# A change to a kernel

A Trainium2 kernel in raw Bass. Each change is traced through the code before it is run; then its result is given, and at the end why.

## The inputs

From the reference program:

~~~python
kernel_name = 'mk_adaln_attn_ffn_d1_seqx_r4_608ff7'
~~~

The reference program's inputs, by name, type and shape:

~~~text
x: float32 [64, 64, 512]
itok_B_0_7: int32 [64]
itok_B_0_6: int32 [64]
L0_cond_weights: float32 [8, 64, 64]
L0_attn_Wq: float32 [512, 2048]
L0_attn_Wk: float32 [512, 2048]
L0_attn_Wv: float32 [512, 2048]
L0_attn_Wb: float32 [512, 16]
L0_attn_bb: float32 [16]
L0_attn_Wg: float32 [512, 2048]
L0_attn_Wo: float32 [2048, 512]
L0_attn_qconv_w: float32 [2048, 4]
L0_attn_qconv_b: float32 [2048]
L0_attn_kconv_w: float32 [2048, 4]
L0_attn_kconv_b: float32 [2048]
L0_attn_qn_w: float32 [128]
L0_attn_qn_b: float32 [128]
L0_attn_kn_w: float32 [128]
L0_attn_kn_b: float32 [128]
L0_cond2_W: float32 [512, 512]
L0_cond2_A: float32 [8, 16, 512]
L0_cond2_Bm: float32 [8, 512, 16]
L0_cond2_scalings: float32 [8]
L0_ffn_weight: float32 [512, 512]
L0_ffn_bias: float32 [512]
~~~

## The kernel

This version passes the check below. Parts that the changes do not touch are left out, as marked.

~~~python
from contextlib import ExitStack
import concourse.bass as bass
from concourse import mybir
F32 = mybir.dt.float32
F32R = mybir.dt.float32r
BF16 = mybir.dt.bfloat16
I32 = mybir.dt.int32
ALU = mybir.AluOpType
ACT = mybir.ActivationFunctionType
AX = mybir.AxisListType
P = 128
LN_EPS = 1e-5
FFN_EPS = 1e-8
QB = 127.0
ROUND = 1.5 * 2.0**23
SPLIT_ORDER = [("o", 0), ("o", 1), ("o", 2), ("o", 3), ("q", 1), ("k", 1), ("g", 1), ("v", 0), ("v", 1),
# ... lines 17 to 23 stand in the diff
    H = Wb.shape[1]
    DK = Wq.shape[1] // H
    KC = D // P
    TOK = B * L
    GROUP = 1024
    HALF = 512
    GROUPS = TOK // GROUP
    TILES = GROUP // P
    HT = HALF // P
    ROWS = GROUP // L
    HROWS = HALF // L
    SET = 4
    SETS = H // SET
    UNITS = SET * 2
# ... lines 38 to 45 left out
               for n, w in (("q", Wq), ("k", Wk), ("g", Wg))}
    wv_parts = Wv.rearrange("(k p) (s c) -> s k p c", p=P, s=SETS)
# ... lines 48 to 53 stand in the diff
            return ctx.enter_context(nc.sbuf_tensor(name, shape, dt))
        def bank(name):
# ... lines 56 to 60 left out
        og_hi, og_lo = sb("og_hi", [P, SET, GROUP], F32R), sb("og_lo", [P, SET, GROUP], F32R)
        acc = sb("acc", [P, TILES, D])
        w_hi = {n: sb(f"w{n}_hi", [P, KC, P], F32R) for n in "qkg"}
        w_lo = {n: sb(f"w{n}_lo", [P, KC, P], F32R) for n in "qkg"}
# ... lines 65 to 72 stand in the diff
        ident_bf = sb("ident_bf", [P, P], BF16)
# ... lines 74 to 80 stand in the diff
        bb_col = sb("bb_col", [H, 1])
        ad_scale = sb("ad_scale", [P, B])
        subj_row = sb("subj_row", [1, B], I32)
        cond_pair = sb("cond_pair", [P, TILES, P])
        beta_tok = sb("beta_tok", [P, TILES, H])
# ... lines 86 to 127 stand in the diff
            return (g * SETS + s) * n + (k + begins_at.get(name, 0))
        def of_group(name, g, n, k):
            return g * n + (k + begins_at.get(name, 0))
# ... lines 131 to 150 left out
            eng.sem_inc(S["passed"], 1)
# ... lines 152 to 156 left out
        def _(sp):
# ... lines 158 to 167 left out
            for i, (cw, cb) in enumerate(((qconv_w, qconv_b), (kconv_w, kconv_b))):
                for s in range(SETS):
                    sp.dma_start(conv_tab[:, s, i, :, 0:4], cw.rearrange("(s j p) t -> s p j t", s=SETS, p=P)[s]
                                 ).then_inc(S["setup_in"], 16)
                    sp.dma_start(conv_tab[:, s, i, :, 4:5], cb.rearrange("(s j p o) -> s p j o", s=SETS, p=P, o=1)[s]
                                 ).then_inc(S["setup_in"], 16)
            for n, w, b in (("q", qn_w, qn_b), ("k", kn_w, kn_b)):
# ... lines 175 to 181 stand in the diff
            sp.dma_start(v[:, 3, 64:65], scalings.rearrange("(n o u) -> n o u", o=1, u=1).broadcast_to([NAD, RANK, 1])
                         ).then_inc(S["setup_in"], 16)
            sp.wait_ge(S["setup_ev"], 4)
            for t in range(KC):
                sp.dma_start(w2t_rows[t * P:(t + 1) * P, :], og_src[:, t, :]).then_inc(S["w2t_out"], 16)
            sp.wait_ge(S["setup_act"], 4)
# ... lines 188 to 198 stand in the diff
                sp.dma_start(raw_slot(name, c), set_src(name, j, 0)).then_inc(S[f"raw_in{c % RAW_SLOTS}"], 16)
            with sp.Fori(0, GROUPS) as g:
                sp.wait_ge(S["pv"], of_set("pv", g, 0, UNITS, 0))
# ... lines 202 to 211 left out
                for u in range(2):
                    sp.wait_ge(S["keep_done"], of_group("keep_done", g, 4, 2 * u + 2))
                    sp.dma_start(keep_rows[:, bass.ds(g * GROUP + u * HALF, HALF)], r["qk"[u]][0:H, :]
                                 ).then_inc(S["keep_out"], 16)
                with sp.Fori(0, SETS) as s:
                    nxt = (s + 1) % SETS
# ... lines 218 to 223 stand in the diff
                    load_keep(0)
                    load_keep(1)
                    for c, (name, j) in enumerate(SPLIT_ORDER):
                        if c in (4, 7, 9, 12, 14, 16):
                            load_keep({4: 2, 7: 3, 9: 4, 12: 5, 14: 6, 16: 7}[c])
                        ahead = name == "v" or j == 0 and name in "qkg"
                        sp.wait_ge(S["w_split"], block_no(g, s, c - RAW_SLOTS + 1))
                        sp.dma_start(raw_slot(name, NFIRST + c), set_src(name, j, nxt if ahead else s)
                                     ).then_inc(S[f"raw_in{(NFIRST + c) % RAW_SLOTS}"], 16)
                for c in range(KC):
# ... lines 234 to 239 stand in the diff
            for i in range(2):
                sp.wait_ge(S[f"out_done{i}"], 16 * GROUPS * TILES // 2)
        @block.gpsimd
        def _(pool):
# ... lines 244 to 270 left out
            with pool.Fori(0, GROUPS) as g:
                with pool.Fori(0, SETS) as s:
# ... lines 273 to 278 left out
                    def split_next(first, last):
                        for c in range(first, last):
# ... lines 281 to 286 left out
                            else:
                                used = 2 * j if j else UNITS
# ... lines 289 to 294 stand in the diff
                            nc.gpsimd.tensor_scalar(r[x_][:], r[x_][:], ln[x_][:, 2:3], ln[x_][:, 1:2],
                                                    ALU.mult, ALU.add).then_inc(S[f"aff_{x_}"], 1)
# ... lines 297 to 315 stand in the diff
                    split("o", c, block_no(g, SETS, c + 1), NFIRST + c, slot_loads(g, SETS, c))
                for i in range(TILES):
                    pool.wait_ge(S["scaled"], of_group("scaled", g, TILES, i + 1))
                    t = gt[i % 2]
                    nc.gpsimd.tensor_tensor(t[:], t[:], bias_b[:], ALU.add).then_inc(S["out_ready"], 1)
                    pool.wait_ge(S["out_ready"], of_group("out_ready", g, TILES, i + 1))
                    nc.gpsimd.tensor_tensor(t[:], t[:], acc[:, i, :], ALU.add).then_inc(S["bias_added"], 1)
        @block.vector
        def _(dve):
            raise_own(dve, "dve")
            count = [0]
            def step(ins):
                count[0] += 1
                ins.then_inc(S["setup_dve"], 1)
                dve.wait_ge(S["setup_dve"], count[0])
# ... lines 331 to 352 left out
            for t in range(KC):
                f = acc[:, KC + t, :]
                step(V.tensor_scalar(f, f, st[:, 6, t:t + 1], ROUND, ALU.mult, ALU.add))
            for t in range(KC):
# ... lines 357 to 371 stand in the diff
            dve.wait_ge(S["setup_pe"], 10)
            for t in range(KC):
                V.tensor_copy(tern[:, :, t * P:(t + 1) * P],
                              h_banks[t][:].bitcast(BF16)[:, 0:D].rearrange("p (k c) -> p k c", k=KC)
# ... lines 376 to 378 left out
            with dve.Fori(0, GROUPS) as g:
# ... lines 380 to 383 left out
                for u in range(2):
                    dve.wait_ge(S["beta_done"], of_group("beta_done", g, 2, u + 1))
                    row = r["qk"[u]][0:H, :]
                    V.tensor_scalar(row, y["qk"[u]][0:H, :], -1.0, 1.0, ALU.mult, ALU.add).then_inc(S["keep_done"], 1)
                    dve.wait_ge(S["keep_done"], of_group("keep_done", g, 4, 2 * u + 1))
                    V.memset(rows8(row)[:, :, 0:1], 0.0).then_inc(S["keep_done"], 1)
                dve.wait_ge(S["beta_t"], of_group("beta_t", g, 1, 1))
                V.tensor_copy(beta_tok[:].rearrange("p i h -> p (i h)"), m0[:, 0:TILES * H]).then_inc(S["beta_tok_done"], 1)
                with dve.Fori(0, SETS) as s:
# ... lines 393 to 407 stand in the diff
                        yy, pp = rows8(y[x_][:]), rows8(pj[x_][:])
                        for k in range(1, 4):
# ... lines 410 to 418 left out
                    def evacuate_v(i):
                        dve.wait_ge(S["v_mm"], of_set("v_mm", g, s, TILES, i + 1))
                        if i == 0:
                            dve.wait_ge(S["pv"], of_set("pv", g, s, UNITS, 0))
                            dve.wait_ge(S["beta_tok_done"], of_group("beta_tok_done", g, 1, 1))
                        bt = beta_tok[:, i, bass.ds(s * SET, SET)].rearrange("p (h o) -> p h o", o=1).broadcast_to([P, SET, P])
                        V.tensor_tensor(v[:, i, :].rearrange("p (h c) -> p h c", h=SET),
                                        gen[i % 2][:].rearrange("p (h c) -> p h c", h=SET), bt, ALU.mult
                                        ).then_inc(S["v_ev"], 1)
                    def weigh(n):
                        dve.wait_ge(S["scores"], of_set("scores", g, s, UNITS, n + 1))
# ... lines 430 to 436 stand in the diff
                        dve.wait_ge(S["gated"], of_set("gated", g, s, UNITS, n + 1))
                        V.tensor_tensor(t[:], m1[:], t[:], ALU.mult).then_inc(S["og_done"], 1)
                        dve.wait_ge(S["og_done"], of_set("og_done", g, s, UNITS, n + 1))
                        V.tensor_copy(hi, t[:]).then_inc(S["oghi_done"], 1)
                        dve.wait_ge(S["oghi_done"], of_set("oghi_done", g, s, UNITS, n + 1))
                        V.tensor_tensor(lo, t[:], hi.bitcast(F32), ALU.subtract).then_inc(S["oglo_done"], 1)
                    def scan(n):
                        dve.wait_ge(S[f"keep_in{n % 2}"], of_set(f"keep_in{n % 2}", g, s, UNITS // 2 * 16, 16 * (n // 2 + 1)))
                        dve.wait_ge(S["pv"], of_set("pv", g, s, UNITS, n))
                        V.tensor_tensor_scan(decay[:], keep[:, n % 2, :], ident4[:].rearrange("p a b -> p (a b)"),
                                             0.0, ALU.mult, ALU.add).then_inc(S["scanned"], 1)
                    def accumulate(i):
                        dve.wait_ge(S["o_mm"], of_set("o_mm", g, s, TILES, i + 1))
                        if i == 0:
                            dve.wait_ge(S["acc_in"], of_group("acc_in", g, 16 * TILES, 16 * TILES))
# ... lines 452 to 459 stand in the diff
                        silu_lo("k", n)
# ... lines 461 to 473 stand in the diff
                    for i in range(HT, TILES):
                        accumulate(i)
# ... lines 476 to 491 left out
                def quantize(u):
# ... lines 493 to 515 left out
                    for i in range(HT):
                        no = HT * u + i
                        a = r["q"] if i % 2 else r["k"]
                        V.tensor_scalar(a[:], h_banks[i][:], st[:, 7, i:i + 1], QB, ALU.mult, ALU.min).then_inc(S["qa"], 1)
                        dve.wait_ge(S["qa"], of_group("qa", g, TILES, no + 1))
                        V.tensor_scalar(a[:], a[:], -QB, ROUND, ALU.max, ALU.add).then_inc(S["qb"], 1)
# ... lines 522 to 537 stand in the diff
                quantize(0)
                scale_out(0)
# ... lines 540 to 543 left out
        def _(act):
            raise_own(act, "act")
            A = nc.scalar
# ... lines 547 to 550 left out
            with act.Fori(0, GROUPS) as g:
# ... lines 552 to 555 left out
                for u in range(2):
                    act.wait_ge(S["z_mm"], of_group("z_mm", g, 2, u + 1))
                    A.activation(y["qk"[u]][0:H, :], h_banks[2 + u][0:H, :], ACT.Sigmoid, bias=bb_col[:]
                                 ).then_inc(S["beta_done"], 1)
                with act.Fori(0, SETS) as s:
# ... lines 561 to 577 stand in the diff
                                     bias=conv[:, i, j, 4:5]).then_inc(S[f"tap0_{x_}"], 1)
                    def silus(x_, n):
                        act.wait_ge(S[f"tap_{x_}"], of_set(f"tap_{x_}", g, s, UNITS * 3, 3 * n + 3))
                        A.activation(s_hi[x_][:], y[x_][:], ACT.Silu).then_inc(S[f"shi_{x_}"], 1)
                        act.wait_ge(S[f"shi_{x_}"], of_set(f"shi_{x_}", g, s, UNITS, n + 1))
# ... lines 583 to 604 stand in the diff
                    for i in range(HT * u, HT * u + HT):
                        act.wait_ge(S["x2_t"], of_group("x2_t", g, TILES, i + 1))
                        A.activation(og_hi[:, :, i * P:(i + 1) * P], gen[i % 2][:].rearrange("p (k c) -> p k c", k=KC),
# ... lines 608 to 619 left out
                def turned(u):
                    for i in range(HT):
                        no = HT * u + i
# ... lines 623 to 630 stand in the diff
                turned(0)
                row_stats(1)
                turned(1)
        @block.tensor
        def _(pe):
            raise_own(pe, "pe")
            T = nc.tensor
            def three(psum, pairs, start=True, stop=True):
                last = None
                for n, (lh, ll, rh, rl) in enumerate(pairs):
                    for m, (a, b) in enumerate(((lh, rh), (lh, rl), (ll, rh))):
                        last = T.matmul(psum, a, b, start=start and n == 0 and m == 0,
                                        stop=stop and n == len(pairs) - 1 and m == 2)
                return last
            pe.wait_ge(S["setup_in"], 16 * SETUP_LOADS)
            pe.wait_ge(S["setup_dve"], 7)
            for k in range(KC):
# ... lines 648 to 651 left out
                for t in range(KC):
                    mm = T.transpose(gen[k % 2][:, t * P:(t + 1) * P], acc[:, t, k * P:(k + 1) * P], ident[:])
                mm.then_inc(S["setup_pe"], 1)
            for k in range(KC):
                mm = T.transpose(m0[:, k * P:(k + 1) * P], v[:, 0, k * P:(k + 1) * P], ident[:])
            mm.then_inc(S["setup_pe"], 1)
            for k in range(KC):
                mm = T.transpose(m1[:, k * P:(k + 1) * P], v[:, 1, k * P:(k + 1) * P], ident[:])
# ... lines 660 to 666 stand in the diff
                mm.then_inc(S["setup_pe"], 1)
            pe.wait_ge(S["setup_ev"], 8)
            pe.wait_ge(S["setup_dve"], SETUP_DVE)
            with pe.Fori(0, GROUPS) as g:
                pe.wait_ge(S["cond_in"], of_group("cond_in", g, 16 * ROWS, 16 * ROWS))
                pe.wait_ge(S["xqt_ev"], of_group("xqt_ev", g, TILES, 0))
                for i in range(TILES):
# ... lines 674 to 676 left out
                    for k in range(KC):
                        mm = T.matmul(gen[i % 2][:, k * P:(k + 1) * P], v[:, i, k * P:(k + 1) * P],
# ... lines 679 to 686 left out
                for u in range(2):
# ... lines 688 to 691 left out
                    for i in range(HT):
                        no = HT * u + i
                        mm = T.transpose(m0[:, no * H:(no + 1) * H], y["qk"[u]][0:H, i * P:(i + 1) * P],
                                         ident[0:H, 0:H])
                mm.then_inc(S["beta_t"], 1)
                with pe.Fori(0, SETS) as s:
                    def variance(n):
# ... lines 699 to 709 stand in the diff
                            c = SPLIT_ORDER.index((x_, j)) + 1 if j else {"q": -2, "k": -1, "g": 0}[x_]
                            pe.wait_ge(S["w_split"], block_no(g, s, c))
                        if x_ == "q":
                            pe.wait_ge(S["gated"], of_set("gated", g, s, UNITS, n))
                        elif x_ == "k":
                            pe.wait_ge(S["tap_k"], of_set("tap_k", g, s, UNITS * 3, 3 * n))
                        else:
                            pe.wait_ge(S["tap_q"], of_set("tap_q", g, s, UNITS * 3, 3 * n + 3))
                        three(pj[x_][:], [(w_hi[x_][:, k, :], w_lo[x_][:, k, :], ht_hi[:, k, cols], ht_lo[:, k, cols])
                                          for k in range(KC)]).then_inc(S[f"proj_{x_}"], 1)
                    def values(i):
                        if i == 0:
                            pe.wait_ge(S["w_split"], block_no(g, s, -3))
                        if i < 2:
                            pe.wait_ge(S["acc_done"], of_set("acc_done", g, s, TILES, 0))
                        else:
                            pe.wait_ge(S["v_ev"], of_set("v_ev", g, s, TILES, i - 1))
                        cols = slice(i * P, (i + 1) * P)
                        three(gen[i % 2][:], [(ht_hi[:, k, cols], ht_lo[:, k, cols], w_hi["v"][:, k, :], w_lo["v"][:, k, :])
# ... lines 729 to 735 stand in the diff
                        T.matmul(cen[x_][:], center[:], s_lo[x_][:], start=False, stop=True).then_inc(S[f"cen_{x_}"], 1)
# ... lines 737 to 748 stand in the diff
                            mm = T.matmul(m1[:, cols], v[:, HT * (n % 2) + i, (n // 2) * P:(n // 2 + 1) * P],
                                          decay[:, cols], start=True, stop=True)
                        mm.then_inc(S["pv"], 1)
                    def project_out(i):
                        if i == 0:
                            pe.wait_ge(S["w_split"], block_no(g, s, 4))
                        if i % HT == 0:
                            pe.wait_ge(S["oglo_done"], of_set("oglo_done", g, s, UNITS, UNITS - 1 + i // HT))
                        if i < 2:
                            pe.wait_ge(S["v_ev"], of_set("v_ev", g, s, TILES, TILES))
                        else:
                            pe.wait_ge(S["acc_done"], of_set("acc_done", g, s, TILES, i - 1))
                        cols = slice(i * P, (i + 1) * P)
# ... lines 762 to 784 stand in the diff
                    for i in range(HT, TILES):
                        project_out(i)
                def turn_x2(u):
                    for i in range(HT * u, HT * u + HT):
# ... lines 789 to 792 left out
                        for k in range(KC):
                            mm = T.transpose(gen[i % 2][:, k * P:(k + 1) * P], acc[:, i, k * P:(k + 1) * P], ident[:])
                        mm.then_inc(S["x2_t"], 1)
# ... lines 796 to 802 stand in the diff
                def dense(u):
                    if u == 0:
                        pe.wait_ge(S["w_split"], block_no(g, SETS, KC))
                        pe.wait_ge(S["gated"], of_set("gated", g, SETS, UNITS, 0))
                    for i in range(HT):
# ... lines 808 to 810 left out
                        cols = slice(u * HALF + i * P, u * HALF + (i + 1) * P)
# ... lines 812 to 814 left out
                    for i in range(HT):
                        cols = slice(i * P, (i + 1) * P)
                        three(h_banks[i][:], [(s_hi["q"][:, cols], s_lo["q"][:, cols], b_hi[:], b_lo[:])],
                              start=False).then_inc(S["h_mm"], 1)
                def ffn(u):
                    def turn(i):
                        no = HT * u + i
                        pe.wait_ge(S["quant"], of_group("quant", g, TILES, no + 1))
                        pe.wait_ge(S["x2_lo"], of_group("x2_lo", g, TILES, TILES))
                        if no >= 2:
# ... lines 825 to 831 stand in the diff
                        pe.wait_ge(S["xqt_ev"], of_group("xqt_ev", g, TILES, no + 1))
# ... lines 833 to 839 stand in the diff
                    for i in range(HT):
# ... lines 841 to 867 left out
    for i, (shape, dtype) in enumerate(_OUTS):
# ... lines 869 to 873 left out
~~~

## The check

Each version is built for the chip and then run in the instruction-level simulator with its race detector on. The run must end, and the outputs must be finite and agree with the reference within bounds. A version can fail by a data race, a semaphore race, a deadlock, NaN or inf, wrong values, a read of memory that it has not written, or a refusal by the build. The simulator fills memory that was never written with NaN and refuses most reads of bytes that still belong to an earlier tile. The race detector takes semaphore waits and drains, with what follows from them, as order. Queue order serves between TensorE's matmuls and transposes, except in the row-tile case below; on another engine it does not order a compute instruction's write after an earlier compute instruction's read, whatever the distance. It also counts as data races, when nothing orders them, two engines on one PSUM bank and 32-partition quadrant, reads included; two matmuls from different row tiles of one tiling mode into one bank and quadrant; and two Pool instructions in which different Q7 cores both read or both write the same 16 partitions, the cores being counted from each operand's start partition. A wait on an engine's compute instruction covers its earlier compute instructions. Most reads of SBUF or PSUM bytes last written under another tensor's name are refused, padding included.

## Change 1, to the kernel above

~~~diff
--- before.py
+++ after.py
@@ -17,7 +17,7 @@
                ("q", 2), ("k", 2), ("g", 2), ("v", 2), ("v", 3), ("q", 3), ("k", 3), ("g", 3),
                ("q", 0), ("k", 0), ("g", 0)]
 FIRST_BLOCKS = [("v", 0), ("v", 1), ("v", 2), ("v", 3), ("q", 0), ("k", 0), ("g", 0)]
-RAW_SLOTS = 4
+RAW_SLOTS = 2
 def adaln_attn_ffn(nc, x, subjects, adapters, cond_w, Wq, Wk, Wv, Wb, bb, Wg, Wo, qconv_w, qconv_b,
                    kconv_w, kconv_b, qn_w, qn_b, kn_w, kn_b, W2, A2, B2, scalings, ffn_w, ffn_b, out):
     B, L, D = x.shape
@@ -48,6 +48,7 @@
     wo_rows = Wo.rearrange("(s j p) d -> s j p d", s=SETS, j=SET)
     keep_rows = nc.dram_tensor("keep_rows", [H, TOK], F32).ap()
     w2t_rows = nc.dram_tensor("w2t_rows", [D, D], F32).ap()
+    lora_parts = nc.dram_tensor("lora_parts", [4, P, D], F32R).ap()
     gamma_row = nc.dram_tensor("gamma_row", [D], F32).ap()
     with ExitStack() as ctx:
         def sb(name, shape, dt=F32):
@@ -65,8 +66,6 @@
         w_hi["v"], w_lo["v"] = sb("wv_hi", [P, KC, D], F32R), sb("wv_lo", [P, KC, D], F32R)
         w_hi["o"], w_lo["o"] = sb("wo_hi", [P, SET, D], F32R), sb("wo_lo", [P, SET, D], F32R)
         raw = sb("raw", [P, RAW_SLOTS, D])
-        a_hi, a_lo = sb("a_hi", [P, KC, P], F32R), sb("a_lo", [P, KC, P], F32R)
-        b_hi, b_lo = sb("b_hi", [P, D], F32R), sb("b_lo", [P, D], F32R)
         wb_hi, wb_lo = sb("wb_hi", [P, KC, P], F32R), sb("wb_lo", [P, KC, P], F32R)
         tern = sb("tern", [P, KC, D], BF16)
         ident = sb("ident", [P, P])
@@ -74,7 +73,6 @@
         ident4 = sb("ident4", [P, HT, P])
         center = sb("center", [P, P], F32R)
         mean = sb("mean", [P, P], F32R)
-        gamma_b, bias_b = sb("gamma_b", [P, D]), sb("bias_b", [P, D])
         conv_tab = sb("conv_tab", [P, SETS, 2, SET, 5])
         conv = sb("conv", [P, 2, SET, 5])
         ln = {"q": sb("ln_q", [P, 3]), "k": sb("ln_k", [P, 3])}
@@ -86,42 +84,49 @@
         y = {n: sb(f"y_{n}", [P, HALF]) for n in "qk"}
         s_hi = {n: sb(f"s_hi_{n}", [P, HALF], F32R) for n in "qk"}
         s_lo = {n: sb(f"s_lo_{n}", [P, HALF], F32R) for n in "qk"}
+        c_ = {n: sb(f"c_{n}", [P, HALF]) for n in "qk"}
+        sq_hi = {n: sb(f"sq_hi_{n}", [P, HALF], F32R) for n in "qk"}
+        sq_lo = {n: sb(f"sq_lo_{n}", [P, HALF], F32R) for n in "qk"}
         r = {n: sb(f"r_{n}", [P, HALF]) for n in "qk"}
+        t_ = {n: sb(f"t_{n}", [P, HALF]) for n in "qk"}
         keep = sb("keep", [P, 2, HALF])
         decay = sb("decay", [P, HALF])
-        gt = [sb("gt0", [P, HALF]), sb("gt1", [P, HALF])]
-        xq = sb("xq", [P, 2, D], BF16)
-        xqt = sb("xqt", [P, 2, KC, P], BF16)
+        gt = [sb(f"gt{i}", [P, HALF]) for i in range(3)]
+        gamma_b, bias_b = c_["q"], c_["k"]
+        a_hi, a_lo = (t[:].rearrange("p (k c) -> p k c", k=KC) for t in (sq_hi["q"], sq_lo["q"]))
+        b_hi, b_lo = sq_hi["k"], sq_lo["k"]
+        xq = [decay[:, :].bitcast(BF16)[:, i * D:(i + 1) * D] for i in range(2)]
+        xqt = [keep[:, i, :].bitcast(BF16)[:, 0:D] for i in range(2)]
         st = sb("st", [P, 12, HT])
         og_src = v[:, 4:8, :]
         eps_ln = sb("eps_ln", [P, 1])
-        SETUP_LOADS = 2 * KC + 1 + KC + 4 * SETS + 4 + 1 + 1 + 1 + 2
+        SETUP_LOADS = 2 * KC + 1 + KC + 4 * SETS + 4 + 1 + 1 + 2
         SETUP_DVE = 33
         pj = {"q": bank("pj_q"), "k": bank("pj_k")}
         pj["g"] = pj["q"]
         cen = {"q": bank("cen_q"), "k": bank("cen_k")}
+        var = cen
         m0, m1 = bank("m0"), bank("m1")
-        var = {"q": m0, "k": m1}
         gen = [bank("gen0"), bank("gen1")]
         h_banks = [pj["q"], pj["k"], cen["q"], cen["k"]]
-        names = """passed setup_in wb_in gamma_out gamma_in w2t_out setup_pool setup_dve setup_act setup_pe setup_ev
-            x_in cond_in acc_in keep_out raw_in0 raw_in1 raw_in2 raw_in3
+        names = """passed setup_in wb_in gamma_out lora_out lora_in rows_in w2t_out setup_pool setup_dve setup_act setup_pe setup_ev
+            x_in cond_in acc_in keep_out raw_in0 raw_in1
             keep_in0 keep_in1 out_done0 out_done1
             conv_ready w_hi_done w_split aff_q aff_k sqlo_q sqlo_k bias_added out_ready
             ht_mm ht_hi_done ht_lo_done z_mm beta_done keep_done beta_t beta_tok_done
             proj_q proj_k proj_g cen_q cen_k var_q var_k scores pv v_mm o_mm
-            tap0_q tap0_k shi_q shi_k silu_q silu_k sqhi_q sqhi_k sq_q sq_k rs_q rs_k r2_q r2_k gated
+            tap0_q tap0_k shi_q shi_k silu_q silu_k sqhi_q sqhi_k sq_q sq_k cc_q cc_k rs_q rs_k r2_q r2_k gated
             tap_q tap_k slo_q slo_k t2_q t2_k u_q u_k n_q n_k v_ev scanned weighed og_done oghi_done
             oglo_done acc_done
             x2_t x2_hi x2_lo xa_mm xam xam_hi xam_lo w2_mm h_mm ssq absmax small seed quant qa qb xq_t xqt_ev
             ffn_mm scaled""".split()
         S = {n: sem(n) for n in names}
         RAISED = {
-            "pe": ["ht_mm", "pv", "h_mm", "o_mm"],
+            "pe": ["ht_mm", "pv", "h_mm", "o_mm", "ffn_mm"],
             "dve": ["quant", "scaled", "tap_q", "tap_k", "acc_done", "scanned", "oglo_done", "weighed", "og_done",
-                    "u_q", "u_k", "n_q", "n_k"],
+                    "t2_q", "t2_k", "slo_q", "slo_k", "n_q"],
             "act": ["xqt_ev", "gated"],
-            "pool": ["bias_added"],
+            "pool": ["bias_added", "n_k", "sqlo_q", "sqlo_k"],
         }
         begins_at = {name: 1 for group in RAISED.values() for name in group}
         def of_set(name, g, s, n, k):
@@ -175,7 +180,6 @@
                 sp.dma_start(ln[n][:, 0:1], w.rearrange("(p o) -> p o", o=1)).then_inc(S["setup_in"], 16)
                 sp.dma_start(ln[n][:, 1:2], b.rearrange("(p o) -> p o", o=1)).then_inc(S["setup_in"], 16)
             sp.dma_start(bb_col[:], bb.rearrange("(p o) -> p o", o=1)).then_inc(S["setup_in"], 16)
-            sp.dma_start(bias_b[:], ffn_b.rearrange("(o d) -> o d", o=1).broadcast_to([P, D])).then_inc(S["setup_in"], 16)
             sp.dma_start(subj_row[:], subjects.rearrange("(o b) -> o b", o=1)).then_inc(S["setup_in"], 16)
             sp.dma_start(v[:, 3, 0:B].bitcast(I32), adapters.rearrange("(o b) -> o b", o=1).broadcast_to([P, B])
                          ).then_inc(S["setup_in"], 16)
@@ -188,11 +192,13 @@
             sp.wait_ge(S["setup_dve"], 15)
             sp.dma_start(gamma_row.rearrange("(t p) -> p t", p=P), st[:, 1, :]).then_inc(S["gamma_out"], 16)
             sp.wait_ge(S["gamma_out"], 16)
-            sp.dma_start(gamma_b[:], gamma_row.rearrange("(o d) -> o d", o=1).broadcast_to([P, D])).then_inc(S["gamma_in"], 16)
             sp.wait_ge(S["w2t_out"], 16 * KC)
             sp.wait_ge(S["setup_pe"], 10)
             sp.wait_ge(S["setup_dve"], SETUP_DVE)
             sp.wait_ge(S["setup_ev"], 8)
+            for i, t in enumerate((sq_hi["q"], sq_lo["q"], sq_hi["k"], sq_lo["k"])):
+                sp.dma_start(lora_parts[i], t[:]).then_inc(S["lora_out"], 16)
+            sp.wait_ge(S["lora_out"], 64)
             for c, (name, j) in enumerate(FIRST_BLOCKS):
                 if c >= RAW_SLOTS:
                     sp.wait_ge(S["w_split"], c - RAW_SLOTS + 1)
@@ -218,6 +224,7 @@
                     def load_keep(n):
                         sp.wait_ge(S["scanned"], of_set("scanned", g, s, UNITS, max(n - 1, 0)))
                         if n == 0:
+                            sp.wait_ge(S["ffn_mm"], of_group("ffn_mm", g, TILES, 0))
                             sp.wait_ge(S["keep_out"], of_group("keep_out", g, 32, 32))
                         row = keep_rows[bass.ds(s * SET + n // 2, 1), bass.ds(g * GROUP + (n % 2) * HALF, HALF)]
                         sp.dma_start(keep[:, n % 2, :], row.broadcast_to([P, HALF])).then_inc(S[f"keep_in{n % 2}"], 16)
@@ -234,6 +241,13 @@
                     sp.wait_ge(S["w_split"], block_no(g, SETS, c - RAW_SLOTS + 1))
                     sp.dma_start(raw_slot("o", NFIRST + c), w2t_rows[c * P:(c + 1) * P, :]
                                  ).then_inc(S[f"raw_in{(NFIRST + c) % RAW_SLOTS}"], 16)
+                for i, t in enumerate((sq_hi["q"], sq_lo["q"], sq_hi["k"], sq_lo["k"])):
+                    n = "qk"[i // 2]
+                    sp.wait_ge(S[f"var_{n}"], of_set(f"var_{n}", g, SETS, UNITS, 0))
+                    sp.dma_start(t[:], lora_parts[i]).then_inc(S["lora_in"], 16)
+                for n, (t, row) in {"q": (gamma_b, gamma_row), "k": (bias_b, ffn_b)}.items():
+                    sp.wait_ge(S[f"n_{n}"], of_set(f"n_{n}", g, SETS, UNITS, 0))
+                    sp.dma_start(t[:], row.rearrange("(o d) -> o d", o=1).broadcast_to([P, D])).then_inc(S["rows_in"], 16)
                 for i in range(TILES):
                     sp.wait_ge(S["bias_added"], of_group("bias_added", g, TILES, i + 1))
                     sp.dma_start(out_rows[g, i], gt[i % 2][:]).then_inc(S[f"out_done{i % 2}"], 16)
@@ -289,6 +303,8 @@
                                 pool.wait_ge(S[f"proj_{name}"], of_set(f"proj_{name}", g, s, UNITS, used))
                             split(name, j, block_no(g, s, c + 1), NFIRST + c, slot_loads(g, s, c))
                     def affine(n):
+                        pool.wait_ge(S["u_k"], of_set("u_k", g, s, UNITS, n + 1))
+                        nc.gpsimd.tensor_tensor(r["k"][:], c_["k"][:], r["k"][:], ALU.mult).then_inc(S["n_k"], 1)
                         for x_ in "qk":
                             pool.wait_ge(S[f"n_{x_}"], of_set(f"n_{x_}", g, s, UNITS, n + 1))
                             passed(pool)
@@ -297,19 +313,23 @@
                     def square_lo(x_, n):
                         pool.wait_ge(S[f"sqhi_{x_}"], of_set(f"sqhi_{x_}", g, s, UNITS, n + 1))
                         pool.wait_ge(S[f"sq_{x_}"], of_set(f"sq_{x_}", g, s, UNITS, n + 1))
-                        nc.gpsimd.tensor_tensor(s_lo[x_][:], y[x_][:], s_hi[x_][:].bitcast(F32), ALU.subtract
+                        nc.gpsimd.tensor_tensor(sq_lo[x_][:], y[x_][:], sq_hi[x_][:].bitcast(F32), ALU.subtract
                                                 ).then_inc(S[f"sqlo_{x_}"], 1)
                     early = {0: (0, 2), 1: (2, 6), 2: (7, 9), 3: (9, 11), 4: (12, 14), 5: (14, 16), 7: (17, 19)}
                     late = {1: (6, 7), 3: (11, 12), 5: (16, 17), 7: (19, 20)}
                     for n in range(UNITS):
                         if n:
-                            affine(n - 1)
+                            square_lo("q", n - 1)
+                            square_lo("k", n - 1)
+                        if n > 1:
+                            affine(n - 2)
                         if n in early:
                             split_next(*early[n])
-                        square_lo("q", n)
-                        square_lo("k", n)
                         if n in late:
                             split_next(*late[n])
+                    square_lo("q", UNITS - 1)
+                    square_lo("k", UNITS - 1)
+                    affine(UNITS - 2)
                     affine(UNITS - 1)
                 for c in range(KC):
                     pool.wait_ge(S["o_mm"], of_set("o_mm", g, SETS, TILES, 0))
@@ -357,15 +377,13 @@
                 f = acc[:, KC + t, :]
                 step(V.tensor_scalar(f, f, ROUND, 1.0, ALU.subtract, ALU.min))
             for t in range(KC):
-                step(V.tensor_scalar(xqt[:, t % 2, :, :].rearrange("p k c -> p (k c)") if t < 2 else xq[:, t % 2, :],
-                                     acc[:, KC + t, :], -1.0, None, ALU.max))
+                step(V.tensor_scalar(xqt[t] if t < 2 else xq[t % 2], acc[:, KC + t, :], -1.0, None, ALU.max))
             for t in range(KC):
                 dve.wait_ge(S["setup_pe"], t + 1)
                 V.tensor_copy(og_src[:, t, :], gen[t % 2][:]).then_inc(S["setup_ev"], 1)
             dve.wait_ge(S["setup_pe"], 5)
-            step(V.tensor_copy(a_hi[:].rearrange("p k c -> p (k c)"), m0[:]))
-            step(V.tensor_tensor(a_lo[:].rearrange("p k c -> p (k c)"), m0[:],
-                                 a_hi[:].rearrange("p k c -> p (k c)").bitcast(F32), ALU.subtract))
+            step(V.tensor_copy(sq_hi["q"][:], m0[:]))
+            step(V.tensor_tensor(sq_lo["q"][:], m0[:], sq_hi["q"][:].bitcast(F32), ALU.subtract))
             dve.wait_ge(S["setup_pe"], 6)
             step(V.tensor_copy(b_hi[:], m1[:]))
             step(V.tensor_tensor(b_lo[:], m1[:], b_hi[:].bitcast(F32), ALU.subtract))
@@ -393,15 +411,14 @@
                     def inverse_std(n):
                         for x_ in "qk":
                             dve.wait_ge(S[f"r2_{x_}"], of_set(f"r2_{x_}", g, s, UNITS, n + 1))
-                            V.scalar_tensor_tensor(out=y[x_][:], in0=var[x_][:], scalar=LN_EPS, in1=y[x_][:],
+                            V.scalar_tensor_tensor(out=t_[x_][:], in0=var[x_][:], scalar=LN_EPS, in1=t_[x_][:],
                                                    op0=ALU.add, op1=ALU.mult).then_inc(S[f"t2_{x_}"], 1)
                         for x_ in "qk":
                             dve.wait_ge(S[f"t2_{x_}"], of_set(f"t2_{x_}", g, s, UNITS, n + 1))
-                            V.scalar_tensor_tensor(out=r[x_][:], in0=y[x_][:], scalar=3.0, in1=r[x_][:],
+                            V.scalar_tensor_tensor(out=r[x_][:], in0=t_[x_][:], scalar=3.0, in1=r[x_][:],
                                                    op0=ALU.subtract, op1=ALU.mult).then_inc(S[f"u_{x_}"], 1)
-                        for x_ in "qk":
-                            dve.wait_ge(S[f"u_{x_}"], of_set(f"u_{x_}", g, s, UNITS, n + 1))
-                            V.tensor_tensor(r[x_][:], cen[x_][:], r[x_][:], ALU.mult).then_inc(S[f"n_{x_}"], 1)
+                        dve.wait_ge(S["u_q"], of_set("u_q", g, s, UNITS, n + 1))
+                        V.tensor_tensor(r["q"][:], c_["q"][:], r["q"][:], ALU.mult).then_inc(S["n_q"], 1)
                     def taps(x_, n):
                         j, i = n // 2, "qk".index(x_)
                         dve.wait_ge(S[f"tap0_{x_}"], of_set(f"tap0_{x_}", g, s, UNITS, n + 1))
@@ -430,7 +447,7 @@
                         dve.wait_ge(S["scanned"], of_set("scanned", g, s, UNITS, n + 1))
                         V.tensor_tensor(decay[:], m0[:], decay[:], ALU.mult).then_inc(S["weighed"], 1)
                     def gate_out(n):
-                        t = gt[n % 2]
+                        t = gt[n % 3]
                         hi = og_hi[:, n // 2, (n % 2) * HALF:(n % 2 + 1) * HALF]
                         lo = og_lo[:, n // 2, (n % 2) * HALF:(n % 2 + 1) * HALF]
                         dve.wait_ge(S["pv"], of_set("pv", g, s, UNITS, n + 1))
@@ -452,8 +469,8 @@
                         V.tensor_tensor(acc[:, i, :], acc[:, i, :], gen[i % 2][:], ALU.add).then_inc(S["acc_done"], 1)
                     dve.wait_ge(S["conv_ready"], of_set("conv_ready", g, s, 1, 1))
                     for n in range(UNITS):
-                        if n:
-                            inverse_std(n - 1)
+                        if n > 1:
+                            inverse_std(n - 2)
                         taps("q", n)
                         silu_lo("q", n)
                         taps("k", n)
@@ -461,13 +478,17 @@
                         if n < 2:
                             for i in range(HT):
                                 evacuate_v(HT * n + i)
+                        if n > 1:
+                            weigh(n - 2)
+                            gate_out(n - 2)
                         if n:
-                            weigh(n - 1)
-                            gate_out(n - 1)
-                        scan(n)
-                    accumulate(0)
+                            scan(n - 1)
+                    inverse_std(UNITS - 2)
+                    weigh(UNITS - 2)
+                    gate_out(UNITS - 2)
+                    scan(UNITS - 1)
                     inverse_std(UNITS - 1)
-                    for i in range(1, HT):
+                    for i in range(HT):
                         accumulate(i)
                     weigh(UNITS - 1)
                     gate_out(UNITS - 1)
@@ -522,16 +543,17 @@
                         dve.wait_ge(S["qb"], of_group("qb", g, TILES, no + 1))
                         if no >= 2:
                             dve.wait_ge(S["xq_t"], of_group("xq_t", g, TILES, no - 1))
-                        V.tensor_scalar(xq[:, i % 2, :], a[:], ROUND, None, ALU.subtract).then_inc(S["quant"], 1)
+                        V.tensor_scalar(xq[i % 2], a[:], ROUND, None, ALU.subtract).then_inc(S["quant"], 1)
                 def scale_out(u):
                     for i in range(HT):
                         no = HT * u + i
                         dve.wait_ge(S["ffn_mm"], of_group("ffn_mm", g, TILES, no + 1))
+                        if no == 0:
+                            dve.wait_ge(S["rows_in"], of_group("rows_in", g, 32, 32))
                         if no >= 2:
                             dve.wait_ge(S[f"out_done{no % 2}"], of_group(f"out_done{no % 2}", g, 8 * TILES, 16 * (no // 2)))
                         V.scalar_tensor_tensor(out=gt[no % 2][:], in0=(m0, m1)[no % 2][:], scalar=st[:, 8 + u, i:i + 1],
                                                in1=gamma_b[:], op0=ALU.mult, op1=ALU.mult).then_inc(S["scaled"], 1)
-                dve.wait_ge(S["gamma_in"], 16)
                 x2_low(0)
                 adapt(0)
                 x2_low(1)
@@ -561,17 +583,19 @@
                     def seed(n):
                         for x_ in "qk":
                             act.wait_ge(S[f"var_{x_}"], of_set(f"var_{x_}", g, s, UNITS, n + 1))
+                            if n:
+                                act.wait_ge(S["scores"], of_set("scores", g, s, UNITS, n))
                             if n == 0:
                                 act.wait_ge(S["keep_out"], of_group("keep_out", g, 32, 32))
                             A.activation(r[x_][:], var[x_][:], ACT.Abs_reciprocal_sqrt, bias=eps_ln[:]
                                          ).then_inc(S[f"rs_{x_}"], 1)
                         for x_ in "qk":
                             act.wait_ge(S[f"rs_{x_}"], of_set(f"rs_{x_}", g, s, UNITS, n + 1))
-                            A.activation(y[x_][:], r[x_][:], ACT.Square).then_inc(S[f"r2_{x_}"], 1)
+                            A.activation(t_[x_][:], r[x_][:], ACT.Square).then_inc(S[f"r2_{x_}"], 1)
                     def first_tap(x_, n):
                         i, j = "qk".index(x_), n // 2
                         act.wait_ge(S[f"proj_{x_}"], of_set(f"proj_{x_}", g, s, UNITS, n + 1))
-                        act.wait_ge(S[f"u_{x_}"], of_set(f"u_{x_}", g, s, UNITS, n))
+                        act.wait_ge(S[f"sqlo_{x_}"], of_set(f"sqlo_{x_}", g, s, UNITS, n))
                         if n == 0:
                             act.wait_ge(S["keep_done"], of_group("keep_done", g, 4, 4))
                         A.activation(y[x_][:], pj[x_][:], ACT.Identity, scale=conv[:, i, j, 3:4],
@@ -583,22 +607,28 @@
                         A.activation(y[x_][:], y[x_][:], ACT.Silu).then_inc(S[f"silu_{x_}"], 1)
                     def squares(x_, n):
                         act.wait_ge(S[f"cen_{x_}"], of_set(f"cen_{x_}", g, s, UNITS, n + 1))
-                        A.activation(s_hi[x_][:], cen[x_][:], ACT.Square).then_inc(S[f"sqhi_{x_}"], 1)
+                        if n:
+                            act.wait_ge(S[f"var_{x_}"], of_set(f"var_{x_}", g, s, UNITS, n))
+                        A.activation(sq_hi[x_][:], cen[x_][:], ACT.Square).then_inc(S[f"sqhi_{x_}"], 1)
                         A.activation(y[x_][:], cen[x_][:], ACT.Square).then_inc(S[f"sq_{x_}"], 1)
+                        act.wait_ge(S[f"n_{x_}"], of_set(f"n_{x_}", g, s, UNITS, n))
+                        if n == 0:
+                            act.wait_ge(S["bias_added"], of_group("bias_added", g, TILES, 0))
+                        A.activation(c_[x_][:], cen[x_][:], ACT.Identity).then_inc(S[f"cc_{x_}"], 1)
                     def gate(n):
                         act.wait_ge(S["proj_g"], of_set("proj_g", g, s, UNITS, n + 1))
-                        act.wait_ge(S["oglo_done"], of_set("oglo_done", g, s, UNITS, max(n - 1, 0)))
-                        A.activation(gt[n % 2][:], pj["g"][:], ACT.Silu).then_inc(S["gated"], 1)
+                        act.wait_ge(S["oglo_done"], of_set("oglo_done", g, s, UNITS, max(n - 2, 0)))
+                        A.activation(gt[n % 3][:], pj["g"][:], ACT.Silu).then_inc(S["gated"], 1)
                     act.wait_ge(S["conv_ready"], of_set("conv_ready", g, s, 1, 1))
                     for n in range(UNITS):
-                        if n:
-                            seed(n - 1)
                         first_tap("q", n)
                         silus("q", n)
                         first_tap("k", n)
                         silus("k", n)
+                        gate(n)
+                        if n:
+                            seed(n - 1)
                         squares("q", n)
-                        gate(n)
                         squares("k", n)
                     seed(UNITS - 1)
                 def x2_high(u):
@@ -623,8 +653,7 @@
                         act.wait_ge(S["xq_t"], of_group("xq_t", g, TILES, no + 1))
                         if no >= 2:
                             act.wait_ge(S["ffn_mm"], of_group("ffn_mm", g, TILES, no - 1))
-                        A.activation(xqt[:, i % 2, :, :], gen[i % 2][:].bitcast(BF16)[:, 0:D]
-                                     .rearrange("p (k c) -> p k c", k=KC), ACT.Identity).then_inc(S["xqt_ev"], 1)
+                        A.activation(xqt[i % 2], gen[i % 2][:].bitcast(BF16)[:, 0:D], ACT.Identity).then_inc(S["xqt_ev"], 1)
                 x2_high(0)
                 x2_high(1)
                 row_stats(0)
@@ -660,7 +689,7 @@
             mm.then_inc(S["setup_pe"], 1)
             pe.wait_ge(S["setup_dve"], 29)
             for t in range(KC):
-                src = xqt[:, t % 2, :, :].rearrange("p k c -> p (k c)") if t < 2 else xq[:, t % 2, :]
+                src = xqt[t] if t < 2 else xq[t % 2]
                 for k in range(KC):
                     mm = T.transpose(h_banks[t][:].bitcast(BF16)[:, k * P:(k + 1) * P], src[:, k * P:(k + 1) * P],
                                      ident_bf[:])
@@ -699,11 +728,9 @@
                         for x_ in "qk":
                             pe.wait_ge(S[f"sqhi_{x_}"], of_set(f"sqhi_{x_}", g, s, UNITS, n + 1))
                             pe.wait_ge(S[f"sqlo_{x_}"], of_set(f"sqlo_{x_}", g, s, UNITS, n + 1))
-                            pe.wait_ge(S["weighed" if x_ == "q" else "og_done"], of_set("weighed" if x_ == "q" else "og_done", g, s, UNITS, n))
-                            if n == 0:
-                                pe.wait_ge(S["beta_tok_done"], of_group("beta_tok_done", g, 1, 1))
-                            T.matmul(var[x_][:], mean[:], s_hi[x_][:], start=True, stop=False)
-                            T.matmul(var[x_][:], mean[:], s_lo[x_][:], start=False, stop=True).then_inc(S[f"var_{x_}"], 1)
+                            pe.wait_ge(S[f"cc_{x_}"], of_set(f"cc_{x_}", g, s, UNITS, n + 1))
+                            T.matmul(var[x_][:], mean[:], sq_hi[x_][:], start=True, stop=False)
+                            T.matmul(var[x_][:], mean[:], sq_lo[x_][:], start=False, stop=True).then_inc(S[f"var_{x_}"], 1)
                     def project(x_, n):
                         j, cols = n // 2, slice((n % 2) * HALF, (n % 2 + 1) * HALF)
                         if n == 0 or n % 2 == 0:
@@ -729,7 +756,7 @@
                                               for k in range(KC)]).then_inc(S["v_mm"], 1)
                     def centre(x_, n):
                         pe.wait_ge(S[f"slo_{x_}"], of_set(f"slo_{x_}", g, s, UNITS, n + 1))
-                        pe.wait_ge(S[f"n_{x_}"], of_set(f"n_{x_}", g, s, UNITS, n))
+                        pe.wait_ge(S[f"t2_{x_}"], of_set(f"t2_{x_}", g, s, UNITS, n))
                         if n == 0:
                             pe.wait_ge(S["beta_done"], of_group("beta_done", g, 2, 2))
                         T.matmul(cen[x_][:], center[:], s_hi[x_][:], start=True, stop=False)
@@ -737,12 +764,16 @@
                     def score(n):
                         pe.wait_ge(S["aff_q"], of_set("aff_q", g, s, UNITS, n + 1))
                         pe.wait_ge(S["aff_k"], of_set("aff_k", g, s, UNITS, n + 1))
+                        pe.wait_ge(S["weighed"], of_set("weighed", g, s, UNITS, n))
+                        if n == 0:
+                            pe.wait_ge(S["beta_tok_done"], of_group("beta_tok_done", g, 1, 1))
                         for i in range(HT):
                             cols = slice(i * P, (i + 1) * P)
                             mm = T.matmul(m0[:, cols], r["k"][:, cols], r["q"][:, cols], start=True, stop=True)
                         mm.then_inc(S["scores"], 1)
                     def attend(n):
                         pe.wait_ge(S["weighed"], of_set("weighed", g, s, UNITS, n + 1))
+                        pe.wait_ge(S["og_done"], of_set("og_done", g, s, UNITS, n))
                         pe.wait_ge(S["v_ev"], of_set("v_ev", g, s, TILES, HT * (n % 2 + 1)))
                         for i in range(HT):
                             cols = slice(i * P, (i + 1) * P)
@@ -762,23 +793,24 @@
                         three(gen[i % 2][:], [(og_hi[:, j, cols], og_lo[:, j, cols], w_hi["o"][:, j, :], w_lo["o"][:, j, :])
                                               for j in range(SET)]).then_inc(S["o_mm"], 1)
                     for n in range(UNITS):
+                        project("q", n)
+                        project("k", n)
                         if n:
                             variance(n - 1)
-                        project("q", n)
-                        project("k", n)
                         if n < 2:
                             for i in range(HT):
                                 values(HT * n + i)
+                        project("g", n)
+                        if n > 1:
+                            score(n - 2)
                         centre("q", n)
-                        if n:
-                            score(n - 1)
-                        project("g", n)
                         centre("k", n)
-                        if n:
-                            attend(n - 1)
-                    project_out(0)
+                        if n > 1:
+                            attend(n - 2)
                     variance(UNITS - 1)
-                    for i in range(1, HT):
+                    score(UNITS - 2)
+                    attend(UNITS - 2)
+                    for i in range(HT):
                         project_out(i)
                     score(UNITS - 1)
                     attend(UNITS - 1)
@@ -796,7 +828,9 @@
                 def adapter_down(u):
                     cols = slice(u * HALF, (u + 1) * HALF)
                     pe.wait_ge(S["x2_lo"], of_group("x2_lo", g, TILES, HT * (u + 1)))
-                    if u:
+                    if u == 0:
+                        pe.wait_ge(S["lora_in"], of_group("lora_in", g, 64, 64))
+                    else:
                         pe.wait_ge(S["scaled"], of_group("scaled", g, TILES, HT * u))
                     three(m0[:], [(a_hi[:, k, :], a_lo[:, k, :], og_hi[:, k, cols], og_lo[:, k, cols])
                                   for k in range(KC)]).then_inc(S["xa_mm"], 1)
@@ -825,7 +859,7 @@
                             pe.wait_ge(S["xqt_ev"], of_group("xqt_ev", g, TILES, no - 1))
                         for k in range(KC):
                             mm = T.transpose(gen[i % 2][:].bitcast(BF16)[:, k * P:(k + 1) * P],
-                                             xq[:, i % 2, k * P:(k + 1) * P], ident_bf[:])
+                                             xq[i % 2][:, k * P:(k + 1) * P], ident_bf[:])
                         mm.then_inc(S["xq_t"], 1)
                     def product(i):
                         no = HT * u + i
@@ -833,7 +867,7 @@
                         if no >= 2:
                             pe.wait_ge(S["scaled"], of_group("scaled", g, TILES, no - 1))
                         for k in range(KC):
-                            mm = T.matmul((m0, m1)[no % 2][:], xqt[:, i % 2, k, :], tern[:, k, :],
+                            mm = T.matmul((m0, m1)[no % 2][:], xqt[i % 2][:, k * P:(k + 1) * P], tern[:, k, :],
                                           start=(k == 0), stop=(k == KC - 1))
                         mm.then_inc(S["ffn_mm"], 1)
                     turn(0)
~~~

### Trace

1. The diff, in order.
 - `RAW_SLOTS` goes from 4 to 2, which leaves `raw_in0` and `raw_in1`.
 - DRAM scratch `lora_parts` is added.
 - `a_*`, `b_*`, `gamma_b`, `bias_b`, `xq` and `xqt` lose their own SBUF and become views of `sq_hi`/`sq_lo`, `c_`, `decay` and `keep`.
 - New tensors are `c_`, `sq_hi`, `sq_lo`, `t_` and a third `gt`.
 - `var = cen` frees `m0`/`m1` from the variance.
 - Semaphores `lora_*`, `rows_in` and `cc_*` are added, and `RAISED` is re-listed.
 - SP saves and reloads the lora parts and the row broadcasts.
 - Pool takes over the k normalisation, and `affine` lags by two.
 - DVE `inverse_std`, `weigh` and `gate_out` lag by two, and `scan` by one.
 - ACT gets `t_`, `c_`, `gt[n % 3]` and a new order.
 - PE gets new waits in `variance`, `centre`, `score` and `attend`, and a new loop order.

2. Space, in bytes per partition. Removed: `raw` 4096, `a`/`b` 8192, `gamma_b`/`bias_b` 4096, `xq` 2048, `xqt` 2048, which is 20480. Added: `c_` 4096, `sq_*` 8192, `t_` 4096, third `gt` 2048, which is 18432. The total shrinks.

3. Views. `decay` is 512 fp32, so its bitcast holds 1024 bf16. With D = 512 the slices `i * D:(i + 1) * D` are 0:512 and 512:1024, in bounds. `xqt[i]` uses the 512 columns of `keep[:, i, :]`, bitcast and cut to D. All views keep their base tensor's name. `SETUP_LOADS` drops by one with the removed `bias_b` load. These agree.

4. Could `squares(0)` overwrite `sq_hi` while the lora save still reads it? SP does `sp.wait_ge(S["lora_out"], 64)` before issuing the first raw block. The first projection needs those blocks split, and `cen_q`, on which `squares` waits, follows the projection. The save is ordered first.

5. First trips, n = 0 and n = 1, in the first group and set. PE at n = 0: `project`, `values(0..3)`, `project("g")`, then `centre`, whose wait is `of_set("t2_q", ..., 0)` = 1, the raised start value. ACT runs `squares(0)`, writing `sq_hi`, `y` and `c_`. Pool's `square_lo(0)` comes at its trip 1.
 PE at n = 1: `variance(0)` has `sqhi`, `sqlo` and `cc`; then `values(4..7)`, `project("g", 1)` and `centre(1)`. The last waits on `pe.wait_ge(S[f"t2_{x_}"], of_set(f"t2_{x_}", g, s, UNITS, n))`, value 2, so one `inverse_std` must have run.
 On DVE, `if n > 1: inverse_std(n - 2)` puts `inverse_std(0)` at the head of trip 2. Can DVE get there while PE stands at `centre(1)`? DVE trip 1 holds `taps(1)`, `silu_lo(1)`, `evacuate_v(4..7)` and `scan(0)`, which needs `keep_in0` and the raised `pv`. None needs `centre(1)`. ACT's `seed(0)` precedes `squares(1)`, so `r2` is available. Trip 1 passes.

6. The two raw slots and Pool. SP issues `load_keep(2)` before block 4, waiting for `scanned` after one scan. That is `scan(0)` on DVE trip 1, as just found, and Pool's split of blocks 2 to 5 is at its trip 1. `square_lo(0)` stands before that split, so `first_tap(1)`, which waits for `sqlo`, is not held up. Nothing closes into a cycle through trip 1.

7. Middle trip, n = 2. PE's new order is:
 `project("g", n)`, `if n > 1: score(n - 2)`, `centre("q", n)`, `centre("k", n)`, `if n > 1: attend(n - 2)`.
 So PE issues `score(0)`, `centre("q", 2)`, `centre("k", 2)`, `attend(0)`. The wait in `centre("q", 2)` is `t2_q` >= 0 + 2 + 1 = 3: the raised 1 plus two completions, `inverse_std(0)` and `inverse_std(1)`.
 DVE trip 2 runs `inverse_std(0)`, raising `t2_q` to 2. Next come `taps("q", 2)`, `silu_lo`, `taps("k", 2)`, `silu_lo`, `weigh(0)`, `gate_out(0)` and `scan(1)`. `inverse_std(1)` is the head of trip 3.

8. Question: can DVE reach trip 3 while PE waits at `centre("q", 2)`? `weigh(0)` waits for `scores` of one completion; `score(0)` stands before the centre, and Pool's `affine(0)` precedes its trip-2 splits, so that is met. `gate_out(0)` then executes `dve.wait_ge(S["pv"], of_set("pv", g, s, UNITS, n + 1))`. With n = 0 this is 0 + 1 + 1 = 2: the raised 1 plus one `attend`. The only `pv` increment after the raise is `mm.then_inc(S["pv"], 1)` in `attend`. `attend(0)` stands on PE after both centres of trip 2.
 The cycle is: PE at `centre("q", 2)` needs `t2_q` = 3 from DVE's `inverse_std(1)`; DVE stands at `gate_out(0)` needing `pv` = 2; that comes from `attend(0)` behind PE's own wait. Each queue's waits hold back what follows.

9. Could the start values loosen this? `t2_q`, `t2_k` and `pv` are all in `RAISED`, and `begins_at` gives each exactly 1, added to every wait. The body of `raise_own` is mostly left out. An excess raise would break the same count in every other wait. Nor can another engine raise `t2_q`: `inverse_std` on DVE is the only printed writer, and it is called only at `n - 2`, then `UNITS - 2` and `UNITS - 1` after the loop.
 The wait also guards real reuse: `var = cen`, and DVE's `t2` step reads the bank that `centre(2)` would overwrite.

10. Other places, briefly. `seed(1)` waits for one score, which `score(0)` gives. `gate(2)` waits for `oglo_done` of zero completions and writes `gt[2]`. `c_` is rewritten only after the `n_` wait. `attend` waits for `weighed` and `og_done`, consistent with `m1` holding only pv in the set loop. No race is visible before trip 2 ends.

11. Weighing. Operands and space check out, and trips 0 and 1 run. At n = 2 of the very first set, PE and DVE wait on each other on every schedule, with no timing able to avoid it. The run is forecast to stop there with `centre("q", 2)` and `gate_out(0)` stuck.

Verdict before the run: it deadlocks (chance of passing: 4 in 100).

### Result

The version was refused by the build.

~~~text
ValueError: only gpsimd can initiate dmas that cast (dtypes that differ, or float32r to float32r), but attempted to cast in_=AP(tensor=SBTensorHandle(name='sq_hi_q', shape=VecI64([128, 512]), dtype=dt.float32r, base_partition=0, manual_sbuf_range=None, manual_base_name=None, donated_from=None), offset=0, ap=[[512, 128], [1, 512]], const_val=None, runtime_checks=(), dep_tracking_offset=None) to out=AP(tensor=DRamTensorHandle(name='lora_parts', shape=VecI64([4, 128, 512]), dtype=dt.float32r, base_partition=0, manual_sbuf_range=None, manual_base_name=None, donated_from=None), offset=0, ap=[[512, 128], [1, 512]], const_val=None, runtime_checks=(), dep_tracking_offset=None)
  line 905, in kernel: adaln_attn_ffn(nc, *args)
  line 161, in adaln_attn_ffn: @block.sync
  line 200, in _: sp.dma_start(lora_parts[i], t[:]).then_inc(S["lora_out"], 16)
~~~

## Trying a fix

The message names the save `sp.dma_start(lora_parts[i], t[:])`: `sq_hi_q` and `lora_parts` are both float32r, which counts as a cast, and only gpsimd may initiate one. The change set it off with its F32R scratch. SP's reload `sp.dma_start(t[:], lora_parts[i])` has the same slip. The save can move plain F32 words; the reload goes to Pool, so that the matmul operands are still written as F32R.

Behind this stand two deadlocks. One is step 8's, cured by issuing `attend(n - 2)` before the centres. The other: block 16 is split on Pool's trip 5, but SP puts `load_keep(7)` before it, which waits for `scan(5)`, now on DVE's trip 6. That trip's taps need `square_lo(5)` from Pool's trip 6. Loading before block 17 breaks the cycle.

~~~diff
--- before.py
+++ after.py
@@ -49,5 +49,5 @@
     keep_rows = nc.dram_tensor("keep_rows", [H, TOK], F32).ap()
     w2t_rows = nc.dram_tensor("w2t_rows", [D, D], F32).ap()
-    lora_parts = nc.dram_tensor("lora_parts", [4, P, D], F32R).ap()
+    lora_parts = nc.dram_tensor("lora_parts", [4, P, D], F32).ap()
     gamma_row = nc.dram_tensor("gamma_row", [D], F32).ap()
     with ExitStack() as ctx:
@@ -198,5 +198,5 @@
             sp.wait_ge(S["setup_ev"], 8)
             for i, t in enumerate((sq_hi["q"], sq_lo["q"], sq_hi["k"], sq_lo["k"])):
-                sp.dma_start(lora_parts[i], t[:]).then_inc(S["lora_out"], 16)
+                sp.dma_start(lora_parts[i], t[:].bitcast(F32)).then_inc(S["lora_out"], 16)
             sp.wait_ge(S["lora_out"], 64)
             for c, (name, j) in enumerate(FIRST_BLOCKS):
@@ -232,6 +232,6 @@
                     load_keep(1)
                     for c, (name, j) in enumerate(SPLIT_ORDER):
-                        if c in (4, 7, 9, 12, 14, 16):
-                            load_keep({4: 2, 7: 3, 9: 4, 12: 5, 14: 6, 16: 7}[c])
+                        if c in (4, 7, 9, 12, 14, 17):
+                            load_keep({4: 2, 7: 3, 9: 4, 12: 5, 14: 6, 17: 7}[c])
                         ahead = name == "v" or j == 0 and name in "qkg"
                         sp.wait_ge(S["w_split"], block_no(g, s, c - RAW_SLOTS + 1))
@@ -242,8 +242,4 @@
                     sp.dma_start(raw_slot("o", NFIRST + c), w2t_rows[c * P:(c + 1) * P, :]
                                  ).then_inc(S[f"raw_in{(NFIRST + c) % RAW_SLOTS}"], 16)
-                for i, t in enumerate((sq_hi["q"], sq_lo["q"], sq_hi["k"], sq_lo["k"])):
-                    n = "qk"[i // 2]
-                    sp.wait_ge(S[f"var_{n}"], of_set(f"var_{n}", g, SETS, UNITS, 0))
-                    sp.dma_start(t[:], lora_parts[i]).then_inc(S["lora_in"], 16)
                 for n, (t, row) in {"q": (gamma_b, gamma_row), "k": (bias_b, ffn_b)}.items():
                     sp.wait_ge(S[f"n_{n}"], of_set(f"n_{n}", g, SETS, UNITS, 0))
@@ -335,4 +331,8 @@
                     pool.wait_ge(S["o_mm"], of_set("o_mm", g, SETS, TILES, 0))
                     split("o", c, block_no(g, SETS, c + 1), NFIRST + c, slot_loads(g, SETS, c))
+                for i, part in enumerate((sq_hi["q"], sq_lo["q"], sq_hi["k"], sq_lo["k"])):
+                    x_ = "qk"[i // 2]
+                    pool.wait_ge(S[f"var_{x_}"], of_set(f"var_{x_}", g, SETS, UNITS, 0))
+                    pool.dma_start(part[:], lora_parts[i]).then_inc(S["lora_in"], 16)
                 for i in range(TILES):
                     pool.wait_ge(S["scaled"], of_group("scaled", g, TILES, i + 1))
@@ -804,8 +804,8 @@
                         if n > 1:
                             score(n - 2)
+                        if n > 1:
+                            attend(n - 2)
                         centre("q", n)
                         centre("k", n)
-                        if n > 1:
-                            attend(n - 2)
                     variance(UNITS - 1)
                     score(UNITS - 2)
~~~

SP then moves no F32R, and Pool's cast leaves already rounded values as they are. Pool's `var_` waits put the reload after the last readers of `sq_hi` and `sq_lo`; four increments of 16 still make 64. With `attend(0)` first, DVE reaches `inverse_std(1)` and `centre("q", 2)` gets its third `t2_q`. `load_keep(7)` still precedes `scan(7)`. The risks are Pool's handling of the casting DMA, the left-out waits and a race that the refusal hid. Chance of passing: 62 in 100.

The patched version passed the check.

The run confirms the patched version as a whole; it was not run on a chip. The patch cures the fault for the check. It holds both centres of a trip back behind `attend(n - 2)`, and `load_keep(7)` back one block. No run showed either deadlock or tested its hunk alone; both rest on the mostly left-out body of `raise_own`, taken to raise each listed semaphore by one, and the second rests also on the left-out body of `split`, which likely waits for the raw load.

## Why change 1 failed

The rule that decides the case is on the Trainium skill's page on DMA: a float32r source is read as float32, so a float32r destination always casts, and a cast during DMA belongs to the GpSimd queue. Equal dtypes on both sides therefore do not make a plain copy. Before the change `a_hi`, `a_lo`, `b_hi` and `b_lo` had their own SBUF, so they needed no save or reload by DMA.

On a chip. The build refuses this version, so no program exists and nothing reaches a chip.

The trace in hindsight. Step 4 looked at the save only for timing (`sp.wait_ge(S["lora_out"], 64)`) and never at its operand types. Step 11 then said "Operands and space check out", yet no step had set the dtype of `lora_parts` beside that of `sq_hi` and the issuer `sp`. The printed `nc.dram_tensor("lora_parts", [4, P, D], F32R)` settled it.

The cycle of steps 7 and 8 recounts correctly, but a refusal by the build comes before any run, so the verdict misses. Step 6 followed the loads of `keep` through trip 1 only; carried on to `load_keep(7)` before block 16, it would have met the second cycle that the try recounts, if `split` waits for its block as is likely.

To carry over. When a change adds a DMA, check the dtype on both sides against the issuing queue: dtypes that differ, and also float32r to float32r, count as a cast, which only gpsimd may start. Do this before tracing any waits.
